# A change to a kernel

A Trainium2 kernel in raw Bass. Each change is traced through the code before it is run; then its result is given, and at the end why.

## The inputs

From the reference program:

~~~python
kernel_name = 'mk_decoder_postln_d2_seqx_r8_8a0f2f'
~~~

The reference program's inputs, by name, type and shape:

~~~text
x: float32 [16, 64, 256]
ctx_2048: float32 [16, 64, 256]
mask_BxS2_ik0: int32 [16, 64]
L0_attn_Wq: float32 [256, 256]
L0_attn_Wk: float32 [64, 256]
L0_attn_Wv: float32 [64, 256]
L0_attn_memory: float32 [64, 64]
L0_attn_memory_norm: float32 [64, 1]
L0_attn_memory_weight: float32 [1]
L0_xattn_Wq: float32 [64, 64]
L0_xattn_bq: float32 [64]
L0_xattn_Wk: float32 [64, 64]
L0_xattn_bk: float32 [64]
L0_xattn_Wv: float32 [64, 64]
L0_xattn_bv: float32 [64]
L0_xattn_Wo: float32 [64, 64]
L0_xattn_bo: float32 [64]
L0_ffn_rw1: float32 [256, 128]
L0_ffn_rw2: float32 [128, 8]
L0_ffn_w1: float32 [8, 256, 1024]
L0_ffn_b1: float32 [8, 1024]
L0_ffn_w2: float32 [8, 1024, 256]
L0_ffn_b2: float32 [8, 256]
L1_attn_Wq: float32 [256, 256]
L1_attn_Wk: float32 [256, 256]
L1_attn_Wv: float32 [256, 256]
L1_attn_Wo: float32 [256, 256]
L1_attn_Wb: float32 [256, 16]
L1_xattn_Wq: float32 [256, 256]
L1_xattn_bq: float32 [256]
L1_xattn_Wk: float32 [256, 256]
L1_xattn_bk: float32 [256]
L1_xattn_Wv: float32 [256, 256]
L1_xattn_bv: float32 [256]
L1_xattn_Wo: float32 [256, 256]
L1_xattn_bo: float32 [256]
L1_xattn_ln_gamma: float32 [256]
L1_xattn_ln_beta: float32 [256]
L1_xattn_residual_scale: float32 []
L1_ffn_gate_weight: float32 [64, 256]
L1_ffn_inv_mapping: int32 [8, 8]
L1_ffn_mask_up_W: float32 [8, 256, 8]
L1_ffn_gate_W: float32 [8, 176, 256]
L1_ffn_gate_qa: float32 [8, 8, 8, 256]
L1_ffn_gate_qb: float32 [8, 8, 176, 8]
L1_ffn_gate_scale: float32 [8, 176]
L1_ffn_up_W: float32 [8, 176, 256]
L1_ffn_up_qa: float32 [8, 8, 8, 256]
L1_ffn_up_qb: float32 [8, 8, 176, 8]
L1_ffn_up_scale: float32 [8, 176]
L1_ffn_down_W: float32 [8, 256, 176]
L1_ffn_down_qa: float32 [8, 8, 8, 176]
L1_ffn_down_qb: float32 [8, 8, 256, 8]
L1_ffn_down_scale: float32 [8, 256]
L1_ffn_sh_gate_W: float32 [352, 256]
L1_ffn_sh_up_W: float32 [352, 256]
L1_ffn_sh_down_W: float32 [256, 352]
~~~

## The kernel

This version passes the check below. Parts that the changes do not touch are left out, as marked.

~~~python
from contextlib import ExitStack
import numpy as np
import concourse.bass as bass
from concourse import mybir
F32 = mybir.dt.float32
F16 = mybir.dt.float16
BF16 = mybir.dt.bfloat16
I32 = mybir.dt.int32
ALU = mybir.AluOpType
ACT = mybir.ActivationFunctionType
AX = mybir.AxisListType
P = 128
B, S, D = 16, 64, 256
NT = B * S // P
# ... lines 15 to 25 left out
CH, CHUNKS = 16, 4
# ... lines 27 to 37 left out
               ("before", P, (P,)), ("full_tiles", P, (NT,)), ("tile_no", P, (ROW_TILES,))],
# ... lines 39 to 67 left out
    def __init__(self, sem, base=0, before=None):
        self.sem, self.n, self.base, self.before = sem, base, base, before
    def by(self, instruction):
        instruction.then_inc(self.sem, 1)
        self.n += 1
        return self.n
# ... lines 74 to 93 left out
def wide(ap, axis, n):
    v = ap.unsqueeze(axis)
    shape = list(v.shape)
    shape[axis] = n
    return v.to_broadcast(shape)
def build(nc, a):
    ctx = ExitStack()
    with ctx:
# ... lines 102 to 104 left out
        def again(name, old, total):
            renamed.append((name, Signal(old.sem, total, old)))
            return renamed[-1][1]
# ... lines 108 to 110 left out
        def bank(i, n=1):
            return psum[:, i * BANK:(i + n) * BANK]
# ... lines 113 to 251 left out
        lanes_ready = signal("lanes_ready")
        r1_ps, r1_sb, lg_ps, p_exp, p_sub = (
            signal(n) for n in ("r1_ps", "r1_sb", "lg_ps", "p_exp", "p_sub"))
        marks_ready, cnt_ps, wc_ready, wct_ps, wct_sb = (
            signal(n) for n in ("marks_ready", "cnt_ps", "wc_ready", "wct_ps", "wct_sb"))
# ... lines 257 to 283 left out
        ti1, nd1 = arena.take(2, CH, CHUNKS * CH), arena.take(CH, CHUNKS * CH)
# ... lines 285 to 288 left out
        kbt1 = [arena.take(B, CHUNKS, 32), ctok.rearrange("p j d -> p (j d)").rearrange("p (b c i) -> p b c i", c=CHUNKS, i=32)]
# ... lines 290 to 292 left out
        xv1 = arena.take(B * KC, P)
# ... lines 294 to 298 left out
        def raw1(w):
            if w >= NT:
                return pt1[:, w, :]
            at = ARENA + w * BANK if w < NT - 2 else xv1_at - (NT - w) * BANK
            return arena.t[:, at:at + BANK]
        assert kw_at + KC * B * S <= xv1_at - 2 * BANK and (NT - 2) * BANK <= BEYOND - KC * B * S
        na1_at = arena.at
        na1 = arena.take(CHUNKS, B * KC, P)
        sq1 = kw1 = na1[:, CHUNKS - 1, B * KC - 4:, :].rearrange("p u x -> p (u x)").rearrange("p (a d) -> p a d", a=2)
        end1_at = arena.at
        arena.at = na1_at
        tst1, rm1 = arena.take(B * KC, CHUNKS * CH), arena.take(4, BANK)
        vb1 = arena.take(B, 8, 34)
        on1 = arena.take(2, D)
        ot1 = arena.take(2, KC, P)
        assert arena.at <= na1_at + 3 * B * KC * P
        arena.at = end1_at
        rk1 = arena.take(NT, H1)
        std1 = arena.take(NT, H1)
        beta1 = arena.take(NT, H1)
        mx1 = arena.take(2, 8)
        rs1 = arena.take(2, H1)
        ident1, causal1 = arena.take(P, dtype=BF16), arena.take(S, dtype=BF16)
        assert arena.at <= w_a1_at
        flat_xt = xt.rearrange("p k n -> p (k n)")
        turn_a, turn_b = (kp1[:, 0, k, 0:2 * D] for k in range(KC))
# ... lines 325 to 331 stand in the diff
         ot1_sb, y1_ps, y1_read, blank1) = (signal(n) for n in (
             "pj1_ps", "pj1_sb", "ss_part", "ss_ready", "ss_std", "bz_exp", "turned1", "tr1_ps", "ft_sb",
             "kb1_ready", "a1_ps", "sm_ready", "sm_exp", "pt_ps", "pt_sb",
             "vb1_ps", "vb1_sb", "o1_ps", "on1_ready", "ot1_ps", "ot1_sb", "y1_ps", "y1_read", "blank1"))
        xv1_blank = again("xv1_blank", v_ps, 2)
        xv1_in = again("xv1_in", kb_ready, NT)
        pads_blank = again("pads_blank", o0_read, 8)
        causal_ready = again("causal_ready", selm_ready, 2)
        g1_ps = again("g1_ps", ontx_ps, B)
        na_act = again("na_act", ontx_sb, B)
        na_dve = again("na_dve", otx_ps, B)
        nd1_ps = again("nd1_ps", r1_ps, 2)
        nd1_sb = again("nd1_sb", r1_sb, 2)
# ... lines 345 to 350 stand in the diff
        rm1_ready = again("rm1_ready", wct_sb, 4)
        solve_ps = again("solve_ps", cnt_ps, 2)
        xv_act = again("xv_act", ce_ps, 1)
        raw_sb = again("raw_sb", ceb_sb, 1)
        ti1_ready = [signal(f"ti1_ready_{g}") for g in range(2)]
        ti1_out = [signal(f"ti1_out_{g}") for g in range(2)]
        tst1_in = [signal(f"tst1_in_{g}") for g in range(2)]
        arena.at = mid0_at
        k_kept = arena.take(KC, B * S)
        w_kv1 = arena.take(columns(PACKS["w_kv1"]))
        kv1 = views(w_kv1, PACKS["w_kv1"])
        assert arena.at <= w1_at
        arena.at = w2_at - columns(PACKS["w_route0"]) - 2 - B * P
        assert low0_at <= arena.at
        v_kept = arena.take(B, P)
        arena.at = w_a1_at - KC * B * S
        ct5 = arena.take(KC, B * S)
        GROUPS, W_ORDER = 4, [*range(NT, 2 * NT), *range(NT)]
        UNITS = B * KC // GROUPS
        SOLVES = CHUNKS * GROUPS
        def invert1(engine, do, step, g):
            inv = ti1[:, g, :, :].rearrange("p j (c i) -> p j c i", c=CHUNKS)
            if g == 0:
                less = nd1.rearrange("p j (c i) -> p j c i", c=CHUNKS)
            else:
                less = bank(0, 2).rearrange("p (i c j) -> p j c i", i=CH, c=CHUNKS)
            terms = (term1, bank(2))[g]
            for j in range(CH - 1):
                n = CH - 1 - j
                term = terms[:, 0:(j + 1) * CHUNKS * n].rearrange("p (m c i) -> p m c i", c=CHUNKS, i=n)
                do(engine.tensor_tensor(out=term, in0=wide(less[:, j, :, j + 1:CH], 1, j + 1),
# ... lines 382 to 392 stand in the diff
        arena.at = ft1_at
        w_x1 = arena.take(columns(PACKS["w_xattn1"]))
        x1 = views(w_x1, PACKS["w_xattn1"])
        kb5 = arena.take(B, KC, 2, S)
        assert arena.at <= xv1_at
        arena.at = xv1_at
        vb5 = arena.take(B, 8, 34)
        s5, pt5 = arena.take(2, 2, 2 * D), arena.take(2, 2 * D)
        mask5 = arena.take(B, dtype=I32)
        attend5, off5 = arena.take(B), arena.take(B)
        FIRST5 = 5
        on5, ot5 = arena.take(2, D), arena.take(2, KC, P)
        rs5 = arena.take(2, H1)
        delta5 = arena.take(NT, D)
        scale5 = arena.take(2)
        bo5 = arena.take(D)
        end5 = arena.at
# ... lines 410 to 512 left out
        def _(sp):
# ... lines 514 to 555 left out
                    sp.dma_start(back[:, slot * NT + 2 * n:slot * NT + 2 * n + 2, :], answers[slot][:, 2 * n:2 * n + 2, :])\
                      .then_inc(back_in[n].sem, 16)
            sp.dma_start(w_a1, a["w_attn1"]).then_inc(loaded["w_attn1"].sem, 16)
            sp.wait_ge(kq5_sb.sem, 4)
            sp.dma_start(a["kept"][0], k_kept.rearrange("p k n -> p (k n)")).then_inc(k5_out.sem, 16)
            sp.wait_ge(v5_sb.sem, 4)
            sp.dma_start(a["kept"][1], v_kept.rearrange("p b x -> p (b x)")).then_inc(v5_out.sem, 16)
            sp.wait_ge(xv1_blank.sem, xv1_blank.base + 1)
            sp.wait_ge(pj1_sb.sem, NT)
            units = xv1.rearrange("p (j i k) x -> p j i (k x)", j=NT, i=2)
            for i in range(2):
                for n in range(CHUNKS):
                    at = S * i + CH * n
                    sp.dma_start(units[32 * n:32 * n + CH, :, i, :], vz1[at:at + CH, :, 0:D]).then_inc(xv1_in.sem, 16)
            for part, (first, end) in enumerate(((0, CH), (CH, KC * B - 4))):
                sp.wait_ge(na_act.sem, na_act.base + end // 2)
                sp.wait_ge(na_dve.sem, na_dve.base + end // 2)
                for chunk in range(1, CHUNKS):
# ... lines 574 to 585 stand in the diff
            sp.wait_ge(a1_ps.sem, NT)
            sp.dma_start(w_x1, a["w_xattn1"]).then_inc(loaded["w_xattn1"].sem, 16)
            sp.wait_ge(solve_ps.sem, solve_ps.base + SOLVES)
            sp.dma_start(k5.rearrange("p k n -> p (k n)"), a["kept"][0]).then_inc(k5_in.sem, 16)
            sp.dma_start(v5.rearrange("p b x -> p (b x)"), a["kept"][1]).then_inc(v5_in.sem, 16)
            sp.dma_start(mask5, a["mask"]).then_inc(mask_in.sem, 16)
            sp.wait_ge(x_norm.sem, 4 * NT)
            sp.wait_ge(kb5_ready.sem, B)
            sp.wait_ge(vb5_ready.sem, 8)
            sp.dma_start(w_f1, a["w_ffn1"]).then_inc(loaded["w_ffn1"].sem, 16)
            def fetch_mix(f):
                mixed, buf = a["mixed"], f % BUFS
                few = mixed[f * KX:(f + 1) * KX, :]
                for k in range(KC):
                    sp.dma_start(wm6[64 * k:64 * k + KX, buf, :], few).then_inc(near_in[buf].sem, 16)
                for half in range(2):
                    sp.dma_start(we6[64 * half:64 * half + 64, buf, :], wide(few, 1, RX)).then_inc(mix_in[buf].sem, 16)
                sp.dma_start(scale6[:, buf, :], mixed[FX * KX + f:FX * KX + f + 1, :].to_broadcast([P, B * S]))\
# ... lines 604 to 630 left out
        def _(pool):
            def do(instruction, s=pool_step):
                pool.wait_ge(s.sem, s.by(instruction))
# ... lines 634 to 693 left out
            do(pool.memset(xv1.rearrange("p u x -> p (u x)"), 0.0), xv1_blank)
            pool.wait_ge(x_norm.sem, 3 * NT)
            pool.wait_ge(k5_out.sem, 16)
            pool.wait_ge(v5_out.sem, 16)
            for keys in kbt1:
                do(pool.memset(keys[:, :, :, CH:32], 0.0), pads_blank)
            pool.tensor_copy(ident1, c["ident"])
            do(pool.tensor_copy(causal1, c["causal"]), causal_ready)
            for j in range(2):
                keys_by_parity(j)
            pool.wait_ge(tr1_ps.sem, NT)
            do(pool.memset(ti1.rearrange("p g j x -> p (g j x)"), 0.0))
            do(pool.memset(spread1, 0.0))
            for m in range(CH):
                pool.memset(ti1.rearrange("p g j (c i) -> p g j c i", c=CHUNKS)[:, :, m, :, m], 1.0)
            do(pool.tensor_copy(spread1[0:32, :].rearrange("p (h i) -> p h i", i=CH), wide(c["ident"][0:32, 0:CH], 1, 8)))
            do(pool.tensor_copy(in_order1.rearrange("p (c i) -> p c i", i=CH),
                                c["ident"].rearrange("p (c w) -> p c w", c=CHUNKS)[:, :, 0:CH]), ti1_blank)
            for j in range(2, 4):
                keys_by_parity(j)
# ... lines 714 to 720 stand in the diff
                do(pool.memset(na1[64:96, 1, units, :], 0.0), unit_pool)
            for chunk in (2, 3):
# ... lines 723 to 728 stand in the diff
            do(pool.memset(v[0:64, :, 0, DH1:DH1 + 1], 1.0), blank1)
            do(pool.memset(v[64:128, :, 1, DH1:DH1 + 1], 1.0), blank1)
            pool.wait_ge(solve_ps.sem, solve_ps.base + SOLVES)
            pool.wait_ge(k5_in.sem, 16)
            for b in range(B):
                kb5_ready.by(pool.tensor_tensor(out=kb5[:, b, :, :, :], in0=wide(k5[:, :, b * S:(b + 1) * S], 2, 2),
                                                in1=wide(wide(c["parity"], 2, S), 1, KC), op=ALU.mult))
            pool.wait_ge(kb5_ready.sem, B)
            pool.wait_ge(vb1_ps.sem, 4)
            pool.wait_ge(v5_in.sem, 16)
            pool.wait_ge(loaded["w_xattn1"].sem, 16)
            for i in range(4):
                mine = vb5[:, 4 * i:4 * i + 4, :, :].rearrange("p b q (r c) -> p (b q) r c", r=2)
                do(pool.memset(mine, 0.0), blank5)
                do(pool.memset(mine[0:64, :, 0, DH1:DH1 + 1], 1.0), blank5)
                do(pool.memset(mine[64:128, :, 1, DH1:DH1 + 1], 1.0), blank5)
                for r in range(2):
                    rows = slice(64 * r, 64 * r + 64)
# ... lines 747 to 767 left out
        def _(pe):
            ident = c["ident"]
            def keep_clock(count, spare, eye=ident):
                for _ in range(count):
                    pe.matmul(bank(spare), eye, wide(eye, 1, BANK // P), start=True, stop=True)
# ... lines 773 to 936 left out
            keep_clock(4, 3)
            def head_rows(h):
                return 32 * (h % 4), 32 * (h % 4) + 32, h // 4
            def first_scores_x(u, tc):
                b, h = divmod(u, HX)
# ... lines 942 to 966 left out
            def pair_x(n):
                b, p = divmod(n, PAIRS)
# ... lines 969 to 1012 left out
            for u in range(NT, 2 * NT + 1):
                if u < 2 * NT:
                    project(u)
                if u == NT + 1:
                    keep_clock(1, 3)
                if u > NT:
                    replicate(u - 1)
            keep_clock(3, 3)
            pe.wait_ge(st_ready.sem, 4 * NT)
            pe.wait_ge(selm_ready.sem, 2)
            for u in range(2 * LEAD):
                for tc in range(2):
                    first_scores_x(u, tc)
                keep_clock(1, 5, ident16)
                if u == HX:
                    turn_max(0)
            for b in range(B + 1):
                for p in range(PAIRS):
# ... lines 1031 to 1038 left out
                    if b == B and p >= 1:
                        keep_clock(2, 5, ident16)
# ... lines 1041 to 1127 left out
            pe.wait_ge(marks_ready.sem, 1)
            pe.matmul(bank(6)[:, 0:E0 * (NT + 1)], c["before"], both[:, :, 1:NT + 2], start=True, stop=False)
            pe.wait_ge(marks_ready.sem, 2)
# ... lines 1131 to 1138 left out
            for half in range(2):
                pe.wait_ge(lanes_ready.sem, half + 1)
# ... lines 1141 to 1146 left out
            keep_clock(2, 7)
# ... lines 1148 to 1210 left out
                    pe.matmul(bank(2 + 2 * (j % 2)), xt[:, k, j * P:(j + 1) * P], a1["wqk"][:, k, :],
                              start=(k == 0), stop=(k == KC - 1))
                for k in range(KC):
                    last = pe.matmul(bank(3 + 2 * (j % 2))[:, 0:D + H1], xt[:, k, j * P:(j + 1) * P], a1["wvb"][:, k, :],
                                     start=(k == 0), stop=(k == KC - 1))
                pj1_ps.by(last)
            def turn_heads1(j):
                pe.wait_ge(turned1.sem, j + 1)
                if j == 0:
                    pe.wait_ge(bz_exp.sem, 1)
                for half, parts in enumerate(((qk1[:, j, 0:D], kw1[:, j % 2, :]), (qk1[:, j, D:2 * D],))):
                    if j >= 1:
                        pe.wait_ge(ft_sb.sem, 2 * (j - 1) + half + 1)
                    for n, src in enumerate(parts):
                        for k in range(KC):
                            last = pe.transpose(bank(6 + half)[:, (2 * n + k) * P:(2 * n + k + 1) * P],
                                                src[:, k * P:(k + 1) * P], ident)
                    tr1_ps.by(last)
# ... lines 1229 to 1238 stand in the diff
                    pe.wait_ge(na_dve.sem, na_dve.base + 2 * m + r - 1)
# ... lines 1240 to 1253 stand in the diff
                        if u == 3:
                            g1_ps.by(last)
            def turn_diagonal(g, banks):
                rows = na1[:, 0, :, :].rearrange("p u (h i) -> p (u h) i", i=CH)
                for i in range(CH):
                    last = pe.matmul(bank(banks[i // 8])[:, i % 8 * S:(i % 8 + 1) * S], rows[:, g * P:(g + 1) * P, i],
                                     in_order1, start=True, stop=True, skip_group_check=True)
                    if i % 8 == 7:
                        nd1_ps.by(last)
            keep_clock(8, 0)
            for j in range(NT + 1):
                if j < NT:
# ... lines 1266 to 1278 stand in the diff
            def scores1(n):
                j = W_ORDER[2 * n] // 2
                if j < 4:
# ... lines 1282 to 1287 stand in the diff
                    pe.matmul(bank(4 + 2 * (n % 2) + g), ident1, wide(causal1, 1, 8), start=True, stop=False,
                              skip_group_check=True)
                for i in range(2):
                    at = slice((2 * j + i) * S, (2 * j + i + 1) * S)
                    for k in range(KC):
                        for r in range(2):
                            to = ((i * KC + k) * 2 + r) * S
                            for quad in range(4):
                                g, e = divmod(quad, 2)
                                rows = slice(32 * quad, 32 * quad + 32)
                                last = pe.matmul(bank(4 + 2 * (n % 2) + g)[64 * e:64 * e + 64, to:to + S], qt1[rows, k, at],
                                                 kwp1[r][rows, k, at], start=False, stop=True,
                                                 tile_position=(32 * quad, 64 * e), skip_group_check=True)
                a1_ps.by(last)
            def turn_probs1(n):
                pe.wait_ge(sm_exp.sem, n + 1)
                if n >= 2:
                    pe.wait_ge(pt_sb.sem, n - 1)
                for i in range(4):
                    last = pe.transpose(bank(6 + n % 2)[:, i * P:(i + 1) * P], sm1[:, n % 2, i * P:(i + 1) * P],
                                        ident)
                pt_ps.by(last)
            def rest_of_chunk(t):
                chunk, group = divmod(t, GROUPS)
                if chunk:
                    pe.wait_ge(xv_act.sem, xv_act.base + 4 * (t - GROUPS) + 4)
                    if chunk == 1:
                        pe.wait_ge(unit_pool.sem, unit_pool.base + 2 * group + 2)
# ... lines 1316 to 1321 stand in the diff
                        pe.wait_ge(rm1_ready.sem, rm1_ready.base + n - 3)
                    for q in range(4):
                        u = UNITS * group + 4 * m + q
                        lhs = na1[rows, chunk, u, :] if chunk else spread1
                        last = pe.matmul(bank(n % 4)[:, q * P:(q + 1) * P], lhs, xv1[rows, u, :], start=True, stop=True)
# ... lines 1327 to 1334 stand in the diff
                    pe.wait_ge(rm1_ready.sem, rm1_ready.base + 2 * t + m + 1)
                    for q in range(4):
                        u = UNITS * group + 4 * m + q
                        last = pe.matmul(bank(4 + t % 2)[32 * q:32 * q + CH, m * P:(m + 1) * P],
                                         tst1[:, u, chunk * CH:(chunk + 1) * CH],
                                         rm1[:, (2 * t + m) % 4, q * P:(q + 1) * P], start=True, stop=True,
                                         tile_position=(0, 32 * q))
                solve_ps.by(last)
            pe.wait_ge(causal_ready.sem, causal_ready.base + 1)
            for n in range(NT):
                scores1(n)
            pe.wait_ge(ti1_ready[1].sem, 1)
            pe.wait_ge(xv1_in.sem, xv1_in.base + 16 * 2 * CHUNKS)
            pe.wait_ge(raw_sb.sem, raw_sb.base + 2 * NT)
            for t in range(SOLVES + 1):
                if t < SOLVES:
                    rest_of_chunk(t)
                if t == 1:
                    keep_clock(2, 5)
# ... lines 1354 to 1359 left out
            for b in range(B):
                if b >= 8 and b % 4 == 0:
                    pe.wait_ge(vb1_sb.sem, b // 4 - 1)
                for r in range(2):
                    last = pe.matmul(bank(6 + b // 4 % 2)[64 * r:64 * r + 64, (b % 4) * P:(b % 4 + 1) * P],
                                     in_order1,
                                     xv1[:, KC * b:KC * b + KC, :].rearrange("p k (q r v) -> p k q r v", r=2,
# ... lines 1367 to 1397 left out
            def scores5(j):
# ... lines 1399 to 1401 left out
                for i in range(2):
                    b = 2 * j + i
                    for k in range(KC):
                        for r in range(2):
                            for quad in range(4):
                                g, e = divmod(quad, 2)
# ... lines 1408 to 1460 left out
            for j in range(NT + 2):
# ... lines 1462 to 1467 left out
                if j == NT + 1:
                    keep_clock(3, 5)
# ... lines 1470 to 1542 left out
            keep_clock(6, 5)
# ... lines 1544 to 1597 left out
        def _(act):
            def do(instruction, s=act_step):
                act.wait_ge(s.sem, s.by(instruction))
            def copy_xt(use, tiles=range(NT)):
                for j in tiles:
                    t = (use - 1) * NT + j
                    act.wait_ge(xt_ps.sem, t + 1)
                    xt_sb.by(act.activation(xt[:, :, j * P:(j + 1) * P],
                                            bank(t % 2)[:, 0:D].rearrange("p (k n) -> p k n", k=KC), ACT.Copy))
# ... lines 1607 to 1615 left out
            def keep_project0(u):
# ... lines 1617 to 1619 left out
                q_sb.by(act.activation(kt0[:, at] if pair is None else q0[:, pair, at], bank(2 + u % 2), ACT.Copy))
            def hi_part(u):
                for p in range(2):
# ... lines 1623 to 1625 left out
                    hi_ready.by(act.activation(hi16[:, u % 2, p, :], replicated(u, p), ACT.Copy))
# ... lines 1627 to 1654 left out
            for n in range(NT):
# ... lines 1656 to 1659 left out
                vx_sb.by(act.activation(dst, src.rearrange("p a (x h c) -> p a x h c", h=2, c=DHX), ACT.Copy))
# ... lines 1661 to 1666 left out
            def keep_values0(b):
# ... lines 1668 to 1672 left out
                ov0_sb.by(act.activation(ov0[:, b // 2 % 2, :, (b % 2) * S:(b % 2 + 1) * S],
                                         bank(6)[:, (b % 2) * D:(b % 2 + 1) * D].rearrange("p (g s) -> p g s", g=NQ), ACT.Copy))
# ... lines 1675 to 1684 left out
            def copy_max(b):
# ... lines 1686 to 1688 left out
                nmtx_sb.by(act.activation(nmtx[:, b % 2, :], bank(6).bitcast(BF16)[:, 2 * D:3 * D], ACT.Copy))
            def copy_out(b):
# ... lines 1691 to 1693 left out
                otx_sb.by(act.activation(otx[:, b % 2, :], bank(6)[:, 0:D], ACT.Copy))
            def copy_back(b):
# ... lines 1696 to 1698 left out
                ontx_sb.by(act.activation(ontx[0:S, b % 2, :], bank(7)[0:S, D:2 * D], ACT.Copy))
# ... lines 1700 to 1731 left out
            for q in range(4):
                rows = slice(32 * q, 32 * q + 2 * E0)
                wct_sb.by(act.activation(wct[rows, 0:2 * P], bank(0)[rows, 0:2 * P], ACT.Copy))
# ... lines 1735 to 1750 left out
            def keep_v5(i):
                act.wait_ge(v5_ps.sem, i + 1)
                v5_sb.by(act.activation(v_kept[:, 4 * i:4 * i + 4, :].rearrange("p b x -> p (b x)"), bank(4 + i % 2), ACT.Copy))
# ... lines 1754 to 1766 left out
            for j in range(NT):
                if j == 2:
                    copy_xt(2, range(4, NT))
                act.wait_ge(pj1_ps.sem, j + 1)
                act.activation(qk1[:, j, :], bank(2 + 2 * (j % 2)), ACT.Copy)
                if j >= 2:
                    act.wait_ge(ss_part.sem, j - 1)
                act.activation(sq1[:, j % 2, :], bank(2 + 2 * (j % 2))[:, D:2 * D], ACT.Square)
                pj1_sb.by(act.activation(vz1[:, j, :], bank(3 + 2 * (j % 2))[:, 0:D + H1], ACT.Copy))
            act.wait_ge(ss_ready.sem, 1)
            ss_std.by(act.activation(std1, rk1, ACT.Sqrt))
            act.wait_ge(pj1_sb.sem, NT)
            bz_exp.by(act.activation(beta1, vz1[:, :, D:], ACT.Exp, scale=-1.0))
            act.wait_ge(k5_out.sem, 16)
            act.wait_ge(v5_out.sem, 16)
            def keep_products(m):
                for r in range(2):
# ... lines 1784 to 1790 stand in the diff
                    act.activation(qt1[:, :, j * P:(j + 1) * P], bank(6)[:, 0:D].rearrange("p (k t) -> p k t", k=KC),
                                   ACT.Copy)
                    if j == 0:
                        act.wait_ge(pads_blank.sem, pads_blank.base + 2)
                    for k in range(KC):
                        last = act.activation(
                            kbt1[k][:, 2 * j:2 * j + 2, :, 0:CH].rearrange("p b c i -> p (b c) i"),
                            bank(6)[:, D + k * P:D + (k + 1) * P].rearrange("p (a i) -> p a i", i=CH), ACT.Copy)
                    ft_sb.by(last)
                    act.wait_ge(tr1_ps.sem, 2 * j + 2)
                    for e in range(2):
                        last = act.activation(kp1[:, e, :, j * P:(j + 1) * P],
# ... lines 1803 to 1819 stand in the diff
                        last = act.activation(
                            kwp1[e][:, k, j * P:(j + 1) * P].rearrange("p (a i) -> p a i", i=CH),
                            kbt1[k][:, 2 * j:2 * j + 2, :, 0:CH].rearrange("p b c i -> p (b c) i"),
                            ACT.Identity, scale=c["parity"][:, e:e + 1])
                parity_act.by(last)
            act.wait_ge(xv1_in.sem, xv1_in.base + 16 * 2 * CHUNKS)
            for n in range(2 * NT):
# ... lines 1827 to 1833 stand in the diff
                if n == NT:
                    for g in range(2):
                        act.wait_ge(ti1_out[g].sem, 16)
                pt_sb.by(act.activation(pt1[:, W_ORDER[n], :], bank(6 + n % 2), ACT.Copy))
            def keep_solved(t):
                chunk = t // GROUPS
                act.wait_ge(solve_ps.sem, solve_ps.base + t + 1)
                for q in range(4):
                    xv_act.by(act.activation(group_units(t, q)[32 * chunk:32 * chunk + CH],
                                             bank(4 + t % 2)[32 * q:32 * q + CH, 0:D].rearrange("p (m x) -> p m x", m=2),
                                             ACT.Copy))
            for n in range(2):
                exp1(n)
            for t in range(SOLVES + 1):
                if t >= 1:
                    keep_solved(t - 1)
                if t < SOLVES:
                    keep_probs(t)
# ... lines 1852 to 1854 left out
            for j in range(NT):
# ... lines 1856 to 1858 left out
                ot1_sb.by(act.activation(ot1[:, j % 2, :, :], bank(2 + j % 2)[:, 0:D]
                                         .rearrange("p (k t) -> p k t", k=KC), ACT.Copy))
# ... lines 1861 to 1874 left out
            def copy_out5(j):
# ... lines 1876 to 1878 left out
                ot5_sb.by(act.activation(ot5[:, j % 2, :, :], bank(0)[:, 0:D]
                                         .rearrange("p (k t) -> p k t", k=KC), ACT.Copy))
# ... lines 1881 to 1908 left out
            for i in range(2):
                act.wait_ge(wd6_ps.sem, wd6_ps.base + i + 1)
                wd6_sb.by(act.activation(wd6[0:E1, i * BANK:(i + 1) * BANK], bank(6 + i)[0:E1, :], ACT.Copy))
# ... lines 1912 to 1914 left out
            for i in range(2):
                act.wait_ge(wt6_ps.sem, wt6_ps.base + i + 1)
                wt6_sb.by(act.activation(wt6[0:FX * KX + FX, i * BANK:(i + 1) * BANK], bank(6 + i)[0:FX * KX + FX, :],
                                         ACT.Copy))
# ... lines 1919 to 1938 left out
        def _(dve):
            def do(instruction, s=dve_step):
                dve.wait_ge(s.sem, s.by(instruction))
# ... lines 1942 to 1960 left out
            def normalise_tiles(tiles):
                for j in tiles:
                    x_norm.by(dve.tensor_scalar(x[:, j, :], x[:, j, :], mean_var[:, j, 0:1], rstd[:, j:j + 1],
                                                ALU.subtract, ALU.mult))
# ... lines 1965 to 1974 left out
            def softmax0(b):
# ... lines 1976 to 1978 left out
                scores = bank(2 * (b % 2), 2).rearrange("p (h t) -> p h t", t=S)
                do(dve.tensor_reduce(mx0[:, b % 2, :], scores, AX.X, ALU.max))
                do(dve.tensor_tensor(out=sm0[:, b % 2, :].rearrange("p (h t) -> p h t", t=S), in0=scores,
                                     in1=wide(mx0[:, b % 2, :], 2, S), op=ALU.subtract), s0_ready)
# ... lines 1983 to 2051 left out
            def row_max(u):
                b, h = divmod(u, HX)
                dve.wait_ge(ax_ps.sem, u + 1)
                ax_max.by(dve.tensor_reduce(nmx[:, b % 2, :, h], bank(u % 2).rearrange("p (t s) -> p t s", t=2),
                                            AX.X, ALU.max, negate=True))
# ... lines 2057 to 2126 left out
            do(dve.tensor_tensor(out=both3, in0=first3, in1=second3, op=ALU.add), marks_ready)
            do(dve.tensor_tensor_scan(earlier.rearrange("p e j -> p (e j)"), r0["reset10"], both.rearrange("p e j -> p (e j)"),
                                      0.0, ALU.mult, ALU.add), marks_ready)
            dve.tensor_tensor(out=prob[:, :, 0:E0], in0=logits0, in1=wide(top8[:, :, 0], 2, E0), op=ALU.subtract)
            do(dve.tensor_tensor(out=prob[:, :, E0:], in0=top8[:, :, 0:2], in1=wide(top8[:, :, 0], 2, 2), op=ALU.subtract),
# ... lines 2132 to 2136 left out
            do(dve.tensor_reduce(tiles0, over0, AX.X, ALU.add))
# ... lines 2138 to 2143 left out
            do(dve.tensor_reduce(slot_row, placed.rearrange("p j (s e) -> p (j s) e", s=2), AX.X, ALU.add))
            do(dve.tensor_tensor(out=past, in0=wide(c["tile_no"], 2, E0 - 1), in1=wide(end0[:, 1:E0], 1, ROW_TILES),
                                 op=ALU.is_ge))
            do(dve.tensor_reduce(tile_e, past, AX.X, ALU.add))
            do(dve.tensor_copy(tile_e_i, tile_e), tiles_ready)
            do(dve.tensor_scalar(tile_row, slot_row, 0.5 - P // 2, TO_TILES, ALU.add, ALU.add))
            do(dve.scalar_tensor_tensor(out=less_lane, in0=tile_row, scalar=TO_TILES, in1=slot_row, op0=ALU.subtract,
                                        op1=ALU.subtract))
            do(dve.tensor_tensor(out=own_tile, in0=wide(tile_row, 2, ROW_TILES), in1=wide(r0["edges"], 1, 2 * NT),
                                 op=ALU.is_equal))
            for half in range(2):
# ... lines 2155 to 2157 left out
                do(dve.tensor_tensor(out=in_lane[:, mine, :], in0=wide(less_lane[:, mine], 2, P), in1=wide(lanes0, 1, NT),
                                     op=ALU.is_equal), lanes_ready)
# ... lines 2160 to 2162 left out
            do(dve.scalar_tensor_tensor(out=spots_i[:, 0, :], in0=spots[:, 0, :], scalar=TO_TOKENS, in1=listed,
                                        op0=ALU.subtract, op1=ALU.subtract), spots_ready)
            do(dve.scalar_tensor_tensor(out=spots[:, 1, :], in0=listed, scalar=0.0, in1=r0["place_no"],
                                        op0=ALU.is_le, op1=ALU.mult))
            do(dve.scalar_tensor_tensor(out=spots_i[:, 1, :], in0=spots[:, 1, :], scalar=2.0 * B * S, in1=listed,
                                        op0=ALU.add, op1=ALU.subtract), spots_ready)
            dve.wait_ge(p_exp.sem, 1)
            do(dve.tensor_reduce(total0, prob[:, :, 0:E0], AX.X, ALU.add))
# ... lines 2171 to 2181 left out
            do(dve.tensor_tensor(out=weight_c[:, :, 0:E0], in0=weight_c[:, :, E0:2 * E0], in1=gates,
                                 op=ALU.subtract), wc_ready)
# ... lines 2184 to 2235 left out
            for j in range(NT):
                dve.wait_ge(pj1_sb.sem, j + 1)
                do(dve.tensor_reduce(rk1[:, j, :], sq1[:, j % 2, :].rearrange("p (h c) -> p h c", c=DH1), AX.X,
                                     ALU.add), ss_part)
                if j == NT - 1:
                    do(dve.tensor_scalar(rk1, rk1, 1e-6, None, ALU.add), ss_ready)
                src, ta, tb = (v.rearrange("p (h c) -> p h c", c=DH1) for v in (qk1[:, j, :], turn_a, turn_b))
                dve.tensor_tensor(out=ta, in0=src, in1=wide(c["cos1"], 1, 2 * H1), op=ALU.mult)
                dve.tensor_tensor(out=tb[:, :, 0:half], in0=src[:, :, half:DH1],
                                  in1=wide(c["sin1"][:, 0:half], 1, 2 * H1), op=ALU.mult)
                do(dve.tensor_tensor(out=tb[:, :, half:DH1], in0=src[:, :, 0:half],
                                     in1=wide(c["sin1"][:, half:DH1], 1, 2 * H1), op=ALU.mult))
                do(dve.tensor_tensor(out=qk1[:, j, :], in0=turn_a, in1=turn_b, op=ALU.add))
            dve.wait_ge(ss_std.sem, 1)
            do(dve.reciprocal(rk1, std1))
            dve.wait_ge(bz_exp.sem, 1)
            do(dve.tensor_scalar(beta1, beta1, 1.0, None, ALU.add))
            do(dve.reciprocal(beta1, beta1))
            do(dve.tensor_scalar(beta1, beta1, 2.0, None, ALU.mult))
            dve.wait_ge(k5_out.sem, 16)
            dve.wait_ge(v5_out.sem, 16)
            def keep_last_products(m):
# ... lines 2258 to 2264 stand in the diff
                    dve.wait_ge(tr1_ps.sem, 2 * (j - 1))
                key = qk1[:, j, D:2 * D].rearrange("p (h c) -> p h c", c=DH1)
                do(dve.tensor_tensor(out=key, in0=key, in1=wide(rk1[:, j, :], 2, DH1), op=ALU.mult))
                do(dve.tensor_tensor(out=kw1[:, j % 2, :].rearrange("p (h c) -> p h c", c=DH1), in0=key,
                                     in1=wide(beta1[:, j, :], 2, DH1), op=ALU.mult), turned1)
                if j >= 2:
                    keep_last_products(j - 2)
            for m in (NT - 2, NT - 1):
                keep_last_products(m)
            dve.wait_ge(na_act.sem, na_act.base + 2 * NT)
            for chunk in (1, 3):
                rows = slice(32 * chunk, 32 * chunk + 32)
                do(dve.tensor_copy(na1[rows, 0, B * KC - 4:, :], na1[rows, chunk, B * KC - 4:, :]), gather_last)
            dve.wait_ge(ti1_blank.sem, ti1_blank.base + 1)
            dve.wait_ge(nd1_ps.sem, nd1_ps.base + 4)
            invert1(dve, do, dve_step, 1)
            def softmax1(n):
                dve.wait_ge(raw_sb.sem, raw_sb.base + n + 1)
                if n >= 2:
# ... lines 2284 to 2292 stand in the diff
                    dve.wait_ge(rest_ps.sem, rest_ps.base + n + 1)
                    if n >= 4:
                        dve.wait_ge(solve_ps.sem, solve_ps.base + n // 2 - 1)
                    do(dve.tensor_tensor(out=rm1[:, n % 4, :].rearrange("p (u h v) -> p u h v", u=4, h=8),
                                         in0=bank(n % 4).rearrange("p (u h v) -> p u h v", u=4, h=8),
                                         in1=wide(wide(c["headmask1"], 2, DH1), 1, 4), op=ALU.mult), rm1_ready)
            for n in range(2):
                softmax1(n)
            for t in range(SOLVES):
                own_heads(t)
                if t + 2 < 2 * NT:
                    softmax1(t + 2)
            for i in range(4):
                dve.wait_ge(vb1_ps.sem, i + 1)
                dve.wait_ge(blank1.sem, 3)
                src = bank(6 + i % 2).rearrange("p (q c) -> p q c", c=DH1)
                dst = vb1[:, 4 * i:4 * i + 4, :, :].rearrange("p b q (r c) -> p (b q) r c", r=2)
# ... lines 2310 to 2355 left out
            def delta_stats(j):
# ... lines 2357 to 2361 left out
                do(dve.scalar_tensor_tensor(out=delta5[:, j, :], in0=delta5[:, j, :], scalar=mean_var[:, j, 0:1],
                                            in1=x1["gamma"], op0=ALU.subtract, op1=ALU.mult))
# ... lines 2364 to 2403 left out
            def shared_hidden(m):
                n, c4 = divmod(m, len(SHARED))
# ... lines 2406 to 2420 left out
            do(dve.tensor_tensor(out=prob6, in0=logits6, in1=wide(top6[:, :, 0], 2, E1), op=ALU.subtract), p6_sub)
# ... lines 2422 to 2425 left out
            do(dve.tensor_reduce(more6, above6, AX.X, ALU.add))
# ... lines 2427 to 2433 left out
            do(dve.tensor_reduce(peak6[:, 0:NT], prob6, AX.X, ALU.add))
# ... lines 2435 to 2446 left out
            do(dve.tensor_reduce(peak6, mix6, AX.X, ALU.max))
            do(dve.tensor_tensor(out=mix6, in0=mix6, in1=wide(peak6, 2, KX), op=ALU.subtract), m6_sub)
            do(dve.tensor_reduce(total6, flat6, AX.X, ALU.add))
            do(dve.tensor_copy(mt6[:, :, FX * KX:], total6.rearrange("p (j f) -> p j f", f=FX)))
            dve.wait_ge(m6_exp.sem, m6_exp.base + 1)
            do(dve.tensor_reduce(peak6, mix6, AX.X, ALU.add))
# ... lines 2453 to 2581 left out
def kernel(**inputs):
# ... lines 2583 to 2663 left out
    aps["inverse"] = nc.dram_tensor("inverse", (B * H1, CHUNKS * CH * CH), F32, kind="Internal").ap()
# ... lines 2665 to 2671 left out
~~~

## The check

Each version is built for the chip and then run in the instruction-level simulator with its race detector on. The run must end, and the outputs must be finite and agree with the reference within bounds. A version can fail by a data race, a semaphore race, a deadlock, NaN or inf, wrong values, a read of memory that it has not written, or a refusal by the build. The simulator fills memory that was never written with NaN and refuses most reads of bytes that still belong to an earlier tile. The race detector takes semaphore waits and drains, with what follows from them, as order. Queue order serves between TensorE's matmuls and transposes, except in the row-tile case below; on another engine it does not order a compute instruction's write after an earlier compute instruction's read, whatever the distance. It also counts as data races, when nothing orders them, two engines on one PSUM bank and 32-partition quadrant, reads included; two matmuls from different row tiles of one tiling mode into one bank and quadrant; and two Pool instructions in which different Q7 cores both read or both write the same 16 partitions, the cores being counted from each operand's start partition. A wait on an engine's compute instruction covers its earlier compute instructions. Most reads of SBUF or PSUM bytes last written under another tensor's name are refused, padding included.

## Change 1, to the kernel above

~~~diff
--- before.py
+++ after.py
@@ -325,7 +325,7 @@
         sm1 = flat_xt[:, 0:4 * D].rearrange("p (a d) -> p a d", a=2)
         term1 = flat_xt[:, 4 * D:5 * D]
         in_order1 = flat_xt[:, 6 * D:6 * D + S]
-        FIRST_TURN = 24
+        POOL_FROM = 6
         spread1 = std1.rearrange("p j h -> p (j h)")
         (pj1_ps, pj1_sb, ss_part, ss_ready, ss_std, bz_exp, turned1, tr1_ps, ft_sb, kb1_ready, a1_ps,
          sm_ready, sm_exp, pt_ps, pt_sb, vb1_ps, vb1_sb, o1_ps, on1_ready, ot1_ps,
@@ -345,6 +345,8 @@
         gather_dma = again("gather_dma", yx_ps, B)
         gather_last = again("gather_last", yx_read, B)
         parity_act = again("parity_act", p_exp, 1)
+        mx_ready = again("mx_ready", lanes_ready, 2)
+        sm_pool = again("sm_pool", marks_ready, 2)
         ti1_blank = again("ti1_blank", lg_ps, 1)
         unit_pool = again("unit_pool", p_sub, 1)
         rest_ps = again("rest_ps", wct_ps, 1)
@@ -382,11 +384,9 @@
                                         in1=wide(inv[:, 0:j + 1, :, j], 3, n), op=ALU.mult))
                 do(engine.tensor_tensor(out=inv[:, 0:j + 1, :, j + 1:CH], in0=inv[:, 0:j + 1, :, j + 1:CH], in1=term,
                                         op=ALU.add), ti1_ready[g] if j == CH - 2 else step)
-        def key_slot(m, r):
-            n = 4 * m + r
-            return n + (2 if n >= FIRST_TURN else 0)
+        GROUP_ORDER = (2, 3, 0, 1)
         def group_units(t, q):
-            return xv1.rearrange("p (s m q) x -> p s m q x", s=GROUPS, q=4)[:, t % GROUPS, :, q, :]
+            return xv1.rearrange("p (s m q) x -> p s m q x", s=GROUPS, q=4)[:, GROUP_ORDER[t % GROUPS], :, q, :]
         arena.at = keep
         q5 = arena.take(KC, B * S)
         assert arena.at <= ft1_at
@@ -574,12 +574,12 @@
                     rows = slice(32 * chunk, 32 * chunk + CH)
                     sp.dma_start(na1[rows, 0, first:end, :], na1[rows, chunk, first:end, :]).then_inc(gather_dma.sem, 16)
                 sp.wait_ge(gather_dma.sem, gather_dma.base + 48 * (part + 1))
-            for g in range(2):
+            for g in (1, 0):
                 mine = a["inverse"][g * P:(g + 1) * P]
                 sp.wait_ge(ti1_ready[g].sem, 1)
                 sp.dma_start(mine, ti1[:, g, :, :].rearrange("p j x -> p (j x)")).then_inc(ti1_out[g].sem, 16)
                 sp.wait_ge(ti1_out[g].sem, 16)
-                if g == 0:
+                if g == 1:
                     sp.wait_ge(nd1_ps.sem, nd1_ps.base + 4)
                 sp.dma_start(tst1[:, g * CH:(g + 1) * CH, :], mine.rearrange("(u h) (j x) -> (h j) u x", h=8, j=CH))\
                   .then_inc(tst1_in[g].sem, 16)
@@ -714,7 +714,7 @@
             pool.wait_ge(nd1_sb.sem, nd1_sb.base + 2)
             invert1(pool, do, pool_step, 0)
             pool.wait_ge(nd1_ps.sem, nd1_ps.base + 4)
-            for group in range(GROUPS):
+            for group in GROUP_ORDER:
                 units = slice(UNITS * group, UNITS * group + UNITS)
                 do(pool.tensor_copy(na1[32:64, 1, units, :].rearrange("p u (h i) -> p (u h) i", i=CH),
                                     wide(c["ident"][32:64, 32:32 + CH], 1, UNITS * 8)), unit_pool)
@@ -723,6 +723,12 @@
                 rows = slice(32 * chunk, 32 * chunk + 32)
                 do(pool.tensor_copy(na1[rows, chunk, :, :].rearrange("p u (h i) -> p (u h) i", i=CH),
                                     wide(c["ident"][rows, 32 * chunk:32 * chunk + CH], 1, B * KC * 8)), unit_pool)
+            for n in range(POOL_FROM, 2 * NT):
+                pool.wait_ge(mx_ready.sem, mx_ready.base + n - POOL_FROM + 1)
+                pool.wait_ge(pt_ps.sem, n - 1)
+                sm = sm1[:, n % 2, :].rearrange("p (h t) -> p h t", t=S)
+                do(pool.tensor_tensor(out=sm, in0=raw1(W_ORDER[n]).rearrange("p (h t) -> p h t", t=S),
+                                      in1=wide(mx1[:, n % 2, :], 2, S), op=ALU.subtract), sm_pool)
             pool.wait_ge(rest_ps.sem, rest_ps.base + 2 * 3 * GROUPS)
             do(pool.memset(vb1.rearrange("p b q c -> p (b q c)"), 0.0), blank1)
             v = vb1.rearrange("p b q (r c) -> p (b q) r c", r=2)
@@ -1229,10 +1235,7 @@
             def free_key_bank(n):
                 if n < 6:
                     return
-                if FIRST_TURN <= n - 6 < FIRST_TURN + 2:
-                    pe.wait_ge(nd1_sb.sem, nd1_sb.base + n - 6 - FIRST_TURN + 1)
-                    return
-                m, r = divmod(n - 6 - (2 if n - 6 >= FIRST_TURN else 0), 4)
+                m, r = divmod(n - 6, 4)
                 if r < 2:
                     pe.wait_ge(na_act.sem, na_act.base + 2 * m + r + 1)
                 else:
@@ -1240,14 +1243,14 @@
             def keys_by_keys(m):
                 pe.wait_ge(ft_sb.sem, 2 * m + 2)
                 for r in range(4):
-                    free_key_bank(key_slot(m, r))
+                    free_key_bank(4 * m + r)
                 for u in range(4):
                     b, k = 2 * m + u // 2, u % 2
                     at = slice(b * S, (b + 1) * S)
                     for r in range(4):
                         rows = slice(32 * r, 32 * r + 32)
                         last = pe.matmul(
-                            bank(key_slot(m, r) % 6).rearrange("p (c u e i) -> p c u e i", c=CHUNKS, u=4, e=2)[:, :, u, :, :],
+                            bank((4 * m + r) % 6).rearrange("p (c u e i) -> p c u e i", c=CHUNKS, u=4, e=2)[:, :, u, :, :],
                             kbt1[k][rows, b, :, :].rearrange("p c i -> p (c i)"),
                             kp1[rows, :, k, at].rearrange("p e (c i) -> p c e i", i=CH),
                             start=True, stop=True, tile_position=(32 * r, 0), skip_group_check=True)
@@ -1266,13 +1269,9 @@
                     turn_heads1(j)
                 if j >= 1:
                     keys_by_keys(j - 1)
-                if j == FIRST_TURN // 4:
-                    pe.wait_ge(gather_dma.sem, gather_dma.base + 48)
-                    pe.wait_ge(ti1_blank.sem, ti1_blank.base + 1)
-                    for n in range(FIRST_TURN, FIRST_TURN + 2):
-                        free_key_bank(n)
-                    turn_diagonal(0, [n % 6 for n in range(FIRST_TURN, FIRST_TURN + 2)])
-            keep_clock(2, 6)
+            pe.wait_ge(gather_dma.sem, gather_dma.base + 48)
+            pe.wait_ge(ti1_blank.sem, ti1_blank.base + 1)
+            turn_diagonal(0, (6, 7))
             pe.wait_ge(gather_dma.sem, gather_dma.base + 96)
             pe.wait_ge(gather_last.sem, gather_last.base + 3)
             turn_diagonal(1, range(2))
@@ -1282,6 +1281,8 @@
                     pe.wait_ge(kb1_ready.sem, j + 1)
                 else:
                     pe.wait_ge(parity_act.sem, parity_act.base + j - 3)
+                if n == 1:
+                    pe.wait_ge(nd1_sb.sem, nd1_sb.base + 2)
                 if n >= 2:
                     pe.wait_ge(raw_sb.sem, raw_sb.base + 2 * (n - 2) + 2)
                 for g in range(2):
@@ -1316,6 +1317,7 @@
                     else:
                         pe.wait_ge(unit_pool.sem, unit_pool.base + 2 * GROUPS + chunk - 1)
                 rows = slice(0, (P, 96, 96, P)[chunk])
+                group = GROUP_ORDER[group]
                 for m in range(2):
                     n = 2 * t + m
                     if n >= 4:
@@ -1327,8 +1329,9 @@
                     rest_ps.by(last)
             def solved_chunk(t):
                 chunk, group = divmod(t, GROUPS)
+                group = GROUP_ORDER[group]
                 if t in (0, GROUPS // 2):
-                    pe.wait_ge(tst1_in[t // 2].sem, 16)
+                    pe.wait_ge(tst1_in[group // 2].sem, 16)
                 if t >= 2:
                     pe.wait_ge(xv_act.sem, xv_act.base + 4 * (t - 2) + 4)
                 for m in range(2):
@@ -1784,7 +1787,7 @@
                     act.wait_ge(g1_ps.sem, g1_ps.base + 4 * m + r + 1)
                     na_act.by(act.activation(
                         na1[:, :, 4 * m:4 * m + 4, 32 * r:32 * r + 32],
-                        bank(key_slot(m, r) % 6).rearrange("p (c u x) -> p c u x", c=CHUNKS, u=4), ACT.Copy))
+                        bank((4 * m + r) % 6).rearrange("p (c u x) -> p c u x", c=CHUNKS, u=4), ACT.Copy))
             for j in range(NT + 1):
                 if j < NT:
                     act.wait_ge(tr1_ps.sem, 2 * j + 1)
@@ -1803,17 +1806,16 @@
                                               bank(7)[:, 0:D].rearrange("p (k t) -> p k t", k=KC), ACT.Identity,
                                               scale=c["less_parity"][:, e:e + 1])
                     ft_sb.by(last)
-                if j == FIRST_TURN // 4 + 1:
-                    for half in range(2):
-                        act.wait_ge(nd1_ps.sem, nd1_ps.base + half + 1)
-                        nd1_sb.by(act.activation(
-                            nd1.rearrange("p j (c i) -> p i c j", c=CHUNKS)[:, 8 * half:8 * half + 8, :, :],
-                            bank((FIRST_TURN + half) % 6).rearrange("p (i c j) -> p i c j", i=8, c=CHUNKS), ACT.Copy))
                 if j >= 1:
                     keep_products(j - 1)
             act.wait_ge(na_act.sem, na_act.base + 2 * NT)
             act.wait_ge(na_dve.sem, na_dve.base + 2 * NT)
             gather_last.by(act.activation(na1[64:96, 0, B * KC - 4:, :], na1[64:96, 2, B * KC - 4:, :], ACT.Copy))
+            for half in range(2):
+                act.wait_ge(nd1_ps.sem, nd1_ps.base + half + 1)
+                nd1_sb.by(act.activation(
+                    nd1.rearrange("p j (c i) -> p i c j", c=CHUNKS)[:, 8 * half:8 * half + 8, :, :],
+                    bank(6 + half).rearrange("p (i c j) -> p i c j", i=8, c=CHUNKS), ACT.Copy))
             for j in range(4, NT):
                 for k in range(KC):
                     for e in range(2):
@@ -1827,7 +1829,10 @@
                 act.wait_ge(a1_ps.sem, n // 2 + 1)
                 raw_sb.by(act.activation(raw1(W_ORDER[n]), bank(4 + 2 * (n // 2 % 2) + n % 2), ACT.Copy))
             def exp1(n):
-                act.wait_ge(sm_ready.sem, n + 1)
+                if n < POOL_FROM:
+                    act.wait_ge(sm_ready.sem, n + 1)
+                else:
+                    act.wait_ge(sm_pool.sem, sm_pool.base + n - POOL_FROM + 1)
                 sm_exp.by(act.activation(sm1[:, n % 2, :], sm1[:, n % 2, :], ACT.Exp, scale=float(DH1) ** -0.5))
             def keep_probs(n):
                 act.wait_ge(pt_ps.sem, n + 1)
@@ -2258,7 +2263,7 @@
                 for r in (2, 3):
                     dve.wait_ge(g1_ps.sem, g1_ps.base + 4 * m + r + 1)
                     na_dve.by(dve.tensor_copy(na1[:, :, 4 * m:4 * m + 4, 32 * r:32 * r + 32],
-                                              bank(key_slot(m, r) % 6).rearrange("p (c u x) -> p c u x", c=CHUNKS, u=4)))
+                                              bank((4 * m + r) % 6).rearrange("p (c u x) -> p c u x", c=CHUNKS, u=4)))
                 dve.wait_ge(na_dve.sem, na_dve.n)
             for j in range(NT):
                 if j >= 2:
@@ -2284,9 +2289,14 @@
                     dve.wait_ge(pt_ps.sem, n - 1)
                 sm = sm1[:, n % 2, :].rearrange("p (h t) -> p h t", t=S)
                 scores = raw1(W_ORDER[n]).rearrange("p (h t) -> p h t", t=S)
-                do(dve.tensor_reduce(mx1[:, n % 2, :], scores, AX.X, ALU.max))
-                do(dve.tensor_tensor(out=sm, in0=scores, in1=wide(mx1[:, n % 2, :], 2, S), op=ALU.subtract),
-                   sm_ready)
+                if n >= POOL_FROM:
+                    if n >= POOL_FROM + 2:
+                        dve.wait_ge(sm_pool.sem, sm_pool.base + n - POOL_FROM - 1)
+                    do(dve.tensor_reduce(mx1[:, n % 2, :], scores, AX.X, ALU.max), mx_ready)
+                else:
+                    do(dve.tensor_reduce(mx1[:, n % 2, :], scores, AX.X, ALU.max))
+                    do(dve.tensor_tensor(out=sm, in0=scores, in1=wide(mx1[:, n % 2, :], 2, S), op=ALU.subtract),
+                       sm_ready)
             def own_heads(t):
                 for m in range(2):
                     n = 2 * t + m
~~~

### Trace

1. Hunks in order.
 - `FIRST_TURN` goes and `POOL_FROM = 6` arrives.
 - `mx_ready` renames `lanes_ready` (base 2); `sm_pool` renames `marks_ready` (base 2).
 - `key_slot` goes, `GROUP_ORDER = (2, 3, 0, 1)` arrives, and `group_units` uses it.
 - Sync: the inverse loop runs g = 1, then 0.
 - Pool: identity fill in `GROUP_ORDER`; new subtract loop n = 6..15 over `raw1`, `mx1`, `sm1`.
 - PE: key banks become `(4 * m + r) % 6`; `turn_diagonal(0)` moves after the key loop into banks 6 and 7; `scores1(1)` waits for `nd1_sb`; group remapped in `rest_of_chunk` and `solved_chunk`.
 - ACT: the `nd1` copies move after `gather_last`; `exp1` waits for `sm_pool` from n = 6.
 - DVE: `softmax1` only reduces from n = 6.

2. Renamed semaphores: are the bases right? `lanes_ready` is raised in `for half in range(2)` by one `do`, giving 2. `marks_ready` is raised by two `do` lines, giving 2. `mx_ready` stays on DVE. `sm_pool` moves to Pool, whose first increment follows `pool.wait_ge(tr1_ps.sem, NT)`, a PE increment issued after PE's `marks_ready` waits; DVE's old increments precede those waits. The increments cannot satisfy an old wait wrongly. Whether the left-out lines reuse these two semaphores again, or count on `sm_ready` reaching 16, is not visible.

3. Key banks. There are 32 slots. `free_key_bank(n)` waits for the reader of slot n-6: n = 6 gives m=0, r=0, `na_act` base+1; n = 8 gives r=2, `na_dve` base+1; n = 31 looks at slot 25, m=6, r=1, `na_act` base+14. The readers ACT and DVE use the same modulus with r below 2 and r of 2, 3. The bank arithmetic agrees on all three engines.

4. `turn_diagonal(0, (6, 7))`: are banks 6 and 7 free? Their last users are the transposes of j = 7, evacuated by ACT up to `ft_sb` 16. `keys_by_keys(7)` already made PE wait `2 * 7 + 2` = 16. The operands: units 0..15 of `na1[:, 0]` need part 0 of the gathers, and `gather_dma.base + 48` is waited for; `in_order1` needs `ti1_blank`, also waited for. Part 1 writes units 16..27 at the same time, which do not overlap the columns `g * P:(g + 1) * P` for g = 0.

5. `turn_diagonal(1, range(2))`: slots 30 and 31 used banks 0 and 1, read by DVE at m=7. `gather_last` base+3 needs DVE's two copies and ACT's copy, all after those reads. Banks 2 to 5 are covered too: slots 26, 27 were read by DVE, slots 28, 29 by ACT before its `gather_last`. DVE's scratch `bank(2)` and `less` in banks 0, 1 are then touched only by DVE until PE's `ti1_ready[1]` wait before `rest_of_chunk`.

6. `scores1`: n=0 writes banks 4, 5, free by step 5. n=1 writes banks 6, 7, which ACT reads for `nd1`; `pe.wait_ge(nd1_sb.sem, nd1_sb.base + 2)` covers both copies. While ACT copies bank 6 after the first `nd1_ps`, PE writes bank 7, a different bank.

7. Could the moved ACT copies close a cycle? ACT issues `gather_last`, then waits `nd1_ps` +1, +2, which `turn_diagonal(0)` raises without needing `gather_last` or any later ACT work. It needs `ti1_blank`, which Pool raises before it waits for `nd1_sb`. PE's `gather_last` +3 wait comes after. `parity_act` follows the copies on ACT, and `scores1(0)`, which needs it, follows both diagonals on PE. No cycle.

8. Inverse order. `solved_chunk` waits at t=0 for `tst1_in[2 // 2]` = 1 and at t=2 for `tst1_in[0]`. Sync writes g=1 first. `tst1` lies over `na1` chunk 0 (2048 of its 4096 floats), and the first write is preceded by `nd1_ps` base+4 under `if g == 1`, after all reads by the diagonals. Units: group 2 gives u = 16..23, in `tst1[:, CH:2 * CH]`, which g=1 filled. The half matches.

9. Group remap. In `rest_of_chunk`, `unit_pool` is waited by position, `2 * group + 2`, before `group = GROUP_ORDER[group]`; Pool fills in that same order, so at t=4 the first two increments belong to group 2. `xv_act` goes by t: at t=4 it needs 4, from `keep_solved(0)`, whose `group_units(0, q)` also names group 2. At t=15 all three name group 1. Both products keep the same u.

10. The Pool subtract: operand legality. `raw1`, `mx1` and `sm1` are all SBUF; the Trainium skill's PSUM page bars GpSimd from PSUM only. Shapes: 512 viewed as 8 by 64, with `mx1` of 8 broadcast over 64. Operands start at partition 0, and `do` waits for each Pool instruction, so neighbouring Pool accesses by other cores (starts 32, 64, 96) are ordered.

11. Its data order. n=6: `mx_ready` base+1 comes from DVE after `raw_sb` 7, so the raw tile, written by ACT, is ordered through DVE. `sm1[:, 0]` was last read by transpose 4; `pt_ps` 5 covers that, and PE had waited `sm_exp` 5, covering ACT's write. n=15: `mx_ready` base+10, `pt_ps` 14, slot 1. Overwrite of raw by `pt1` at n=7: `keep_probs(7)` waits `pt_ps` 8, reached only through `sm_exp`, `sm_pool`. Closed there.

12. `mx1` reuse. n=6 and 7 replace values read by DVE itself at 4 and 5 under `do`. n=8 waits `sm_pool` base+1, the Pool read of 6; n=15 waits base+8, the read of 13. Right slot each time.

13. Progress of the softmax chain. `exp1(6)` needs Pool n=6, which needs DVE `softmax1(6)` at t=4 after `own_heads(4)`, needing `rest_ps` for t=4, which needs `keep_solved(0)` and the first `unit_pool` pair. Pool does every fill before the loop, and `invert1` on Pool needs only `nd1_sb`. At n=8, `keep_probs` waits `ti1_out` of both halves, raised by Sync without the softmax. After its loop Pool waits `rest_ps` +24, which PE raises at t=11, with no need for the later `blank1`. No circle appears.

14. Late load: does the `k5`/`v5` load still follow Pool's read at n=15? It waits for all 16 `solve_ps`. Formerly DVE's own order gave that; now it rests on `turn_probs1(15)`, which waits `sm_exp` 16, standing before `solved_chunk(15)` on PE. Those lines (1354 to 1359) are left out, as is where `k5` lies. Pool's own `kb5` writes come after `do` on its reads.

15. `ti1`/`nd1` lifetime: `pt1[:, 0..7]` is written from n=8, after both `ti1_out`, hence after Pool's inversion has read `nd1`. The later inversion loses no printed guard.

16. Forecast: no fault followed from the printed lines. The riskiest new access is Pool's read of `raw1` and write of `sm1`, closed by `mx_ready` and `pool.wait_ge(pt_ps.sem, n - 1)`, with reuse of `mx1` closed by the DVE wait on `sm_pool`. The remaining doubt is in step 14 and in unseen reuse of the renamed semaphores. The version is expected to pass.

Verdict before the run: it passes the check (chance of passing: 81 in 100).

### Result

The version passed the check. It also gave the right result on a Trainium2 chip.

## Why change 1 passed

A near version deadlocked:

~~~text
DeadlockException: Deadlock detected!
simulate(): machine quiescent with 52 timeline(s) still parked — deadlock:
  core 0 I-1116: parked on SemWait { wait: SyncWait { sync_type: semaphore, id: 167, ant_name: Some("lanes_ready"), wait_mode: sem_ge_imm, wait_value: Some(3), wait_reg: None }, receive_overhead_ns: 8 }
  core 0 I-11641: parked on SemWait { wait: SyncWait { sync_type: semaphore, id: 204, ant_name: Some("sm_ready"), wait_mode: sem_ge_imm, wait_value: Some(11), wait_reg: None }, receive_overhead_ns: 11 }
[cut]
~~~

From that version to this one:

~~~diff
--- before.py
+++ after.py
@@ -347,4 +347,5 @@
         parity_act = again("parity_act", p_exp, 1)
         mx_ready = again("mx_ready", lanes_ready, 2)
+        sm_pool = again("sm_pool", marks_ready, 2)
         ti1_blank = again("ti1_blank", lg_ps, 1)
         unit_pool = again("unit_pool", p_sub, 1)
@@ -728,5 +729,5 @@
                 sm = sm1[:, n % 2, :].rearrange("p (h t) -> p h t", t=S)
                 do(pool.tensor_tensor(out=sm, in0=raw1(W_ORDER[n]).rearrange("p (h t) -> p h t", t=S),
-                                      in1=wide(mx1[:, n % 2, :], 2, S), op=ALU.subtract), sm_ready)
+                                      in1=wide(mx1[:, n % 2, :], 2, S), op=ALU.subtract), sm_pool)
             pool.wait_ge(rest_ps.sem, rest_ps.base + 2 * 3 * GROUPS)
             do(pool.memset(vb1.rearrange("p b q c -> p (b q c)"), 0.0), blank1)
@@ -1829,5 +1830,8 @@
                 raw_sb.by(act.activation(raw1(W_ORDER[n]), bank(4 + 2 * (n // 2 % 2) + n % 2), ACT.Copy))
             def exp1(n):
-                act.wait_ge(sm_ready.sem, n + 1)
+                if n < POOL_FROM:
+                    act.wait_ge(sm_ready.sem, n + 1)
+                else:
+                    act.wait_ge(sm_pool.sem, sm_pool.base + n - POOL_FROM + 1)
                 sm_exp.by(act.activation(sm1[:, n % 2, :], sm1[:, n % 2, :], ACT.Exp, scale=float(DH1) ** -0.5))
             def keep_probs(n):
@@ -2288,5 +2292,5 @@
                 if n >= POOL_FROM:
                     if n >= POOL_FROM + 2:
-                        dve.wait_ge(sm_ready.sem, n - 1)
+                        dve.wait_ge(sm_pool.sem, sm_pool.base + n - POOL_FROM - 1)
                     do(dve.tensor_reduce(mx1[:, n % 2, :], scores, AX.X, ALU.max), mx_ready)
                 else:
~~~

The change splits one stream of score tiles between two engines: DVE subtracts for tiles 0 to 5, Pool for 6 to 15. The easiest break was the semaphore both would report on. `by` adds to one Python counter and returns it, and `do` waits for that returned number, so the number follows the order in which the code is written. Pool's block stands before DVE's.

The near version gave Pool `sm_ready` as well. Pool's ten subtracts, written first, took counts 1 to 10, so DVE's first subtract got 11. The message shows that number: a wait on `sm_ready` for 11, likely DVE's own `do` after tile 0. Its increment brings the semaphore to 1 only. DVE then never reaches the first `mx_ready` reduce, and Pool waits for it: base 2 plus 1 is the `lanes_ready` wait for 3 in the message.

Here `sm_pool = again("sm_pool", marks_ready, 2)` gives Pool its own count, so DVE's six are 1 to 6 and Pool's ten are base+1 to base+10. `exp1` chooses by `n < POOL_FROM`, and DVE guards `mx1` with `sm_pool`. The rule comes from the code of `by` and `do`; the message fits it in both numbers.

The trace in hindsight. Steps 11 to 13 decided it: they follow `mx_ready`, `sm_pool` and `pt_ps` through tiles 6, 8 and 15, and the recount agrees (base+10 and `pt_ps` 14 at tile 15, base+8 for `mx1`). What is missing is the near version's fault: step 2 checks the bases, yet no step asks whether a `do` waits for a number that also counts another engine block's increments. Step 5 names such a shared signal, `gather_last`, raised by ACT and by DVE, without asking it; there it is harmless, since ACT's increment needs nothing that DVE does afterwards. Steps 14 and 15 rested on left-out lines (the place of `turn_probs1`, of `k5` and of `pt1`), as did step 2 on reuse of the renamed semaphores; the pass shows no fault the checker sees there. The separate chip run gave the right result.

To carry over. When part of a loop moves to another engine in this kernel, check that no `do` waits for a number that counts another engine block's increments where those depend on this engine's later work, since `by` numbers increments in written order and `do` waits for that number.
